# A change to a kernel

A Trainium2 kernel in raw Bass. Each change is traced through the code before it is run; then its result is given, and at the end why.

## The inputs

From the reference program:

~~~python
kernel_name = 'mk_xattn_ffn_d1_seqx_r2_2a6144'
~~~

The reference program's inputs, by name, type and shape:

~~~text
x: float32 [1, 4096, 512]
ctx_1024: float32 [1, 3202, 512]
L0_xattn_Wk: float32 [512, 512]
L0_xattn_Wv: float32 [512, 512]
L0_xattn_bv: float32 [512]
L0_xattn_Wq: float32 [512, 512]
L0_xattn_bq: float32 [512]
L0_xattn_Wo: float32 [512, 512]
L0_xattn_bo: float32 [512]
L0_ffn_w_router: float32 [512, 16]
L0_ffn_w_fc: float32 [16, 512, 256]
L0_ffn_w_gate: float32 [16, 512, 256]
L0_ffn_w_proj: float32 [16, 256, 512]
~~~

## The kernel

This version passes the check below. Parts that the changes do not touch are left out, as marked.

~~~python
from contextlib import ExitStack
import concourse.bass as bass
from concourse import mybir
ALU = mybir.AluOpType
ACT = mybir.ActivationFunctionType
AX_X = mybir.AxisListType.X
F32, F16, BF16, I32 = mybir.dt.float32, mybir.dt.float16, mybir.dt.bfloat16, mybir.dt.int32
P = 128
EPS = 1e-5
XN_S = 2.0 ** 10
W_S = 2.0 ** 10
CTX_S = 2.0 ** 7
# ... lines 13 to 22 left out
def build(nc, x, ctx_in, Wk, Wv, bv, Wq, bq, Wo, bo, w_router, w_fc, w_gate, w_proj, out):
    _, T, D = x.shape
    S = ctx_in.shape[1]
    E, _, H = w_fc.shape
    KT = D // P
    NT = T // P
# ... lines 29 to 32 left out
    CAP = 2 * T // E
    SM = float(D) ** -0.5
    assert D == 512 and 0 < TAIL <= 42 and CAP == 512 and NK == 3 * NG + 1 and H == 2 * P
# ... lines 36 to 38 left out
    q_dram = nc.dram_tensor("q_dram", [NT, KT, P, 2 * P], F16, kind="Internal").ap()
    x1_dram = nc.dram_tensor("x1_dram", [NT, P, D], F32, kind="Internal").ap()
    rows_dram = nc.dram_tensor("rows_dram", [T, 2 * D], F16, kind="Internal").ap()
    TW = 16
    tbl_dram = nc.dram_tensor("tbl_dram", [2 * E * CAP, TW], F32, kind="Internal").ap()
    eo_dram = nc.dram_tensor("eo_dram", [E * CAP, D], F32, kind="Internal").ap()
    with ExitStack() as whole:
        def sem(name):
            return whole.enter_context(nc.semaphore(name))
# ... lines 48 to 60 left out
        with ExitStack() as attn:
            S_PAD = -(-S // 16) * 16
            kT = sb("kT", [P, 2 * KT, S_PAD], F16, attn)
            vv = sb("vv", [P, NK, 2, D], F16, attn)
            v_tail = sb("v_tail", [3 * TAIL, D], F16, attn)
# ... lines 66 to 69 left out
def setup(nc, v):
    sb, sem = v["sb"], v["sem"]
    x_t, ctx2, q_dram, tbl_dram, TW = (v[n] for n in ("x_t", "ctx2", "q_dram", "tbl_dram", "TW"))
    Wk, Wv, bv, Wq, bq, Wo, bo = (v[n] for n in ("Wk", "Wv", "bv", "Wq", "bq", "Wo", "bo"))
    D, S, KT, NT, G4, NG, NK, TAIL, E, CAP = (v[n] for n in ("D", "S", "KT", "NT", "G4", "NG", "NK", "TAIL", "E", "CAP"))
    ident, nhalf, eps_c, bo_row, s_const = (v[n] for n in ("ident", "nhalf", "eps_c", "bo_row", "s_const"))
    kT, vv, v_tail = v["kT"], v["vv"], v["v_tail"]
    with ExitStack() as c:
        x_raw = sb("x_raw", [P, G4, D], F32, c)
        xs = sb("xs", [P, 2, D], F32, c)
        x16 = sb("x16", [P, 2, 2 * D], F16, c)
        c16 = sb("c16", [P, 2, 2 * D], F16, c)
        xnT = sb("xnT", [P, 2, 2 * KT, G4 * P], F16, c)
        q_f = sb("q_f", [P, 2, G4 * P], F32, c)
        q_st = sb("q_st", [P, 2, G4, 2, P], F16, c)
        m_w = sb("m_w", [P, KT, 2, D], F16, c)
        g_w = sb("g_w", [P, KT, 2, D], F16, c)
# ... lines 87 to 101 left out
        ZW = E * CAP * TW // P // 4
        zrow = sb("zrow", [P, ZW], F32, c)
        tail_f = sb("tail_f", [TAIL, D], F32, c)
        tail_hi = sb("tail_hi", [TAIL, D], F16, c)
        tail_lo = sb("tail_lo", [TAIL, D], F16, c)
# ... lines 107 to 149 left out
        with nc.Block() as block:
            @block.sync
            def _(sp):
# ... lines 153 to 180 left out
                def step(g, b, next_x, more_x, more_c):
                    for k in range(G4):
                        if k < 3:
                            sp.wait_ge(c_lo, 3 * g + k + 1)
                            if more_c:
                                load_c(3 * (g + 1) + k, k)
                            elif k == 0:
                                load_c(NK - 1, 0)
                            transpose_c(3 * g + k, k, (b + k) % 2)
                        elif not more_c:
                            sp.wait_ge(c_lo, NK)
                            transpose_c(NK - 1, 0, 0)
                        if k == 0 and (not isinstance(g, int) or g > 0):
                            store_q(g - 1, G4 - 1)
                        if next_x:
                            sp.wait_ge(x_lo, G4 * (g + 1) + k + 1)
                            if more_x:
                                load_x(G4 * (g + 2) + k, k)
                            transpose_x(k, 1 - b)
                        if k > 0:
                            store_q(g, k - 1)
                step(0, 0, True, True, True)
                with sp.Fori(1, NG - 3, 2) as g:
# ... lines 204 to 212 left out
            def _(pool):
# ... lines 214 to 232 left out
                def step(g, more_x, last_x):
                    for k in range(G4):
                        if more_x and not (last_x and k == G4 - 1):
                            deviation(G4 * (g + 1) + k + 1)
                        q_low(g, k)
                with pool.Fori(0, NG - 2) as g:
# ... lines 239 to 242 left out
            def _(act):
# ... lines 244 to 248 left out
                n_zero = P * ZW // TW
# ... lines 250 to 267 left out
                def q_float(g, k):
                    act.wait_ge(mm_pe, 2 * KT + G4 * g + k + 1)
                    if k >= 2 or not isinstance(g, int) or g > 0:
# ... lines 271 to 297 left out
                def step(g, b, more_x, last_x):
                    for k in range(G4):
                        if k < 2:
                            ctx_high(g, k + 1, (b + k + 1) % 2)
                        elif k == 3:
                            ctx_high(g + 1, 0, 1 - b)
                        if more_x and not (last_x and k == G4 - 1):
                            x_high(g + 1 if k < G4 - 1 else g + 2, (k + 1) % G4, (k + 1) % 2)
                        q_float(g, k)
                        if k > 0:
                            values_high(3 * g + k - 1, k - 1)
                step(0, 0, True, False)
                with act.Fori(1, NG - 3, 2) as g:
# ... lines 311 to 320 left out
            def _(dve):
# ... lines 322 to 382 left out
                def step(g, b, more_x, last_x):
                    for k in range(G4):
                        tile = more_x and not (last_x and k == G4 - 1)
                        n, slot = G4 * (g + 1) + k + 1, (k + 1) % G4
                        if tile:
                            stats(n, slot, 16 * (g + 2 if k < G4 - 1 else g + 3))
                        if k != 2:
                            c = k + 1 if k < 2 else k
                            ctx_low(3 * g + c, c % 3, (b + c) % 2)
                        if tile:
                            normed(n, slot)
                            x_low(n, slot % 2)
                        q_high(g, k)
                        if k > 0:
                            values_low(3 * g + k - 1, k - 1)
                step(0, 0, True, False)
                with dve.Fori(1, NG - 3, 2) as g:
# ... lines 400 to 406 left out
            def _(pe):
# ... lines 408 to 468 left out
                def step(g, b):
                    for k in range(G4):
                        q_mm(g, k, b)
                        if k > 0:
                            values(3 * g + k - 1, k - 1, g)
                step(0, 0)
                with pe.Fori(1, NG - 1, 2) as g:
# ... lines 476 to 479 left out
def wait_for(engine, semaphore, n):
    if not isinstance(n, int) or n > 0:
        engine.wait_ge(semaphore, n)
def attend(nc, v):
    sb, sem = v["sb"], v["sem"]
    x_t, q_dram, x1_dram, rows_dram, w_router = (v[n] for n in ("x_t", "q_dram", "x1_dram", "rows_dram", "w_router"))
    tbl_dram, TW = v["tbl_dram"], v["TW"]
    D, S, KT, NT, NK, TAIL, E, CAP, SM = (v[n] for n in ("D", "S", "KT", "NT", "NK", "TAIL", "E", "CAP", "SM"))
# ... lines 488 to 493 left out
    with ExitStack() as c_:
        def buf(name, shape, dt):
            return sb(name, shape, dt, c_)
        qt = buf("qt", [P, KT, 2 * P], F16)
        s_sb = buf("s_sb", [P, S], F32)
        p_sb = buf("p_sb", [P, S], F32)
        p_hl = buf("p_hl", [P, 2, NK * P], F16)
        pT = buf("pT", [P, 2, NK, P], F16)
# ... lines 502 to 507 left out
        th16 = buf("th16", [P, TAIL], F16)
        tail3 = buf("tail3", [P, 3, TAIL], F32)
        tailT = buf("tailT", [3 * TAIL, P], F16)
        x_in = buf("x_in", [P, D], F32)
# ... lines 512 to 514 left out
        row16 = buf("row16", [P, 2 * D], F16)
        xrT = buf("xrT", [P, 2 * KT, P], F16)
        w_r16 = buf("w_r16", [P, KT, 2, E], F16)
# ... lines 518 to 532 left out
        before = buf("before", [P, P], BF16)
# ... lines 534 to 542 left out
        tok_all = buf("tok_all", [P, NT, TW], F32)
        tok = buf("tok", [P, TW], F32)
# ... lines 545 to 586 left out
        with nc.Block() as block:
            @block.sync
            def _(sp):
                def load_q(t):
                    sp.dma_start(qt[:], q_dram[bass.ds(t, 1)].rearrange("a k p c -> p (a k) c")).then_inc(q_in, 16)
                def load_x(t):
                    sp.dma_start(x_in[:], x_t[bass.ds(t, 1)].rearrange("a p c -> p (a c)")).then_inc(x_ld, 16)
# ... lines 594 to 596 left out
                def store_rows(t):
                    sp.wait_ge(xs_lo, t + 1)
                    wait_for(sp, lg_pe, t)
                    if isinstance(t, int):
                        sp.dma_start_transpose(xrT[:], row16[:]).then_inc(xr_in, 16)
                    sp.dma_start(rows_dram[bass.ds(P * t, P), :], row16[:]).then_inc(r_out, 16)
                    if not isinstance(t, int):
# ... lines 604 to 618 left out
                def step(t, post, more):
                    transpose_p(t, True)
                    if post:
                        store_x1(t - 1)
                        store_rows(t - 1)
                    if more:
                        sp.wait_ge(sc_pe, NCH * (t + 2))
                        load_q(t + 2)
                step(0, False, True)
                step(1, True, True)
                with sp.Fori(2, NT - 2) as t:
# ... lines 630 to 638 left out
            def _(pool):
                pool.memset(before[:], 1.0).then_inc(a_const, 1)
# ... lines 641 to 648 left out
                pool.iota(tok_all[:], [[P, NT], [0, TW]], base=0, channel_multiplier=1,
                          allow_small_or_imprecise_dtypes=True).then_inc(a_const, 1)
                pool.wait_ge(a_const, 9)
                pool.affine_select(out=before[:], in_=before[:], compare_op=ALU.is_gt, fill=0.0, base=0,
                                   pattern=[[1, P]], channel_multiplier=-1).then_inc(a_const, 1)
                def add_bias(t):
                    pool.wait_ge(x_ld, 16 * (t + 1))
                    wait_for(pool, x1_rdy, t)
                    pool.tensor_tensor(xb[:], x_in[:], bo_row[:], ALU.add).then_inc(xb_rdy, 1)
# ... lines 658 to 662 left out
                def scatter(t):
# ... lines 664 to 670 left out
                    for k in range(2):
                        pool.indirect_dma_start(tbl_dram, bass.IndirectOffsetOnAxis(ap=idx[:, k:k + 1], axis=0),
                                                tok[:], None, bounds_check=2 * E * CAP - 1,
                                                oob_is_err=False).then_inc(scat, 16)
                def step(t):
                    deviation(t - 1)
                    add_bias(t)
                    scatter(t - 1)
                add_bias(0)
                step(1)
                with pool.Fori(2, NT) as t:
# ... lines 682 to 686 left out
            def _(act):
                def exponentials(t):
                    act.wait_ge(bias_rdy, t + 1)
                    if not isinstance(t, int) or t > 0:
# ... lines 691 to 707 left out
                def step(t, post, more):
                    if post:
                        rows_high(t - 1)
                    if more:
                        exponentials(t + 1)
                    if post:
                        router_sum(t - 1)
# ... lines 715 to 719 left out
                with act.Fori(2, NT - 1) as t:
# ... lines 721 to 726 left out
            def _(dve):
# ... lines 728 to 816 left out
                def step(t, post, more):
                    if post:
                        residual(t - 1)
                    inverse(t)
                    for c in range(NCH if more else 0):
                        evacuate(t + 1, c)
                        if c == 2:
                            if post:
                                normed(t - 1)
                                rows_low(t - 1)
                            tail_in(t)
                    if not more:
                        normed(t - 1)
                        rows_low(t - 1)
                        tail_in(t)
                    if more:
                        bias(t + 1)
                    if post:
                        route(t - 1)
                    if more:
                        low(t + 1)
                    if post:
                        place(t - 1)
# ... lines 840 to 849 left out
                with dve.Fori(2, NT - 1) as t:
# ... lines 851 to 860 left out
            def _(pe):
# ... lines 862 to 864 left out
                    wait_for(pe, sc_ev, NCH * t if c < 3 else NCH * t + c - 2)
                    for k in range(KT):
                        q_hi, q_lo = qt[:, k, 0:P], qt[:, k, P:2 * P]
                        lo, hi = 512 * c, 512 * c + width[c]
                        last = three_passes(pe, sc[c % 3][:, 0:width[c]], (q_hi, q_lo),
                                            (kT[:, k, lo:hi], kT[:, KT + k, lo:hi]), k == 0, k == KT - 1)
                    last.then_inc(sc_pe, 1)
                def tail_T(t):
                    pe.wait_ge(tail_rdy, t + 1)
                    wait_for(pe, tl_rdy, t)
                    pe.transpose(ps_l[0:3 * TAIL, 0:P], tail3[:].rearrange("p a k -> p (a k)"), ident[:]).then_inc(tl_pe, 1)
                def times_values(t, post, more):
                    wait_for(pe, x1_rdy, t)
                    pe.wait_ge(pT_in, 32 * (t + 1))
                    for k in range(NK):
                        three_passes(pe, acc[:], (pT[:, 0, k, :], pT[:, 1, k, :]), (vv[:, k, 0, :], vv[:, k, 1, :]),
                                     k == 0, False)
                        if post and not more and k == NK // 3:
                            logits(t - 1)
                        if post and k == (NK // 2 if more else NK - 4):
                            places(t - 1)
                    pe.wait_ge(tl_rdy, t + 1)
                    pe.matmul(acc[:], tailT[:], v_tail[:], start=False, stop=True).then_inc(pv_pe, 1)
                def logits(t):
                    pe.wait_ge(xr_in, 16 * (t + 1))
                    wait_for(pe, idx_rdy, t)
                    for k in range(KT):
                        pe.matmul(ps_m[:, 0:2 * E], xrT[:, k, :], w_r16[:, k].rearrange("p h e -> p (h e)"),
                                  start=(k == 0), stop=False)
                    for k in range(KT):
                        last = pe.matmul(ps_m[:, 0:E], xrT[:, KT + k, :], w_r16[:, k, 0, :],
                                         start=False, stop=(k == KT - 1))
                    last.then_inc(lg_pe, 1)
                def places(t):
                    pe.wait_ge(oh_rdy, t + 1)
                    pe.matmul(ps_m[:, 0:2 * E], before[:], oh[:].rearrange("p k e -> p (k e)"), start=True, stop=False)
                    pe.matmul(ps_m[:, 0:2 * E], ones_b[:], acc_oh[:].rearrange("p k e -> p (k e)"),
                              start=False, stop=True).then_inc(pos_pe, 1)
                def step(t, post, more):
                    for c in range(NCH if more else 0):
                        scores(t + 1, c)
                        if c == 1:
                            tail_T(t)
                    if not more:
                        tail_T(t)
                    if post and more:
                        logits(t - 1)
                    times_values(t, post, more)
                for c in range(NCH):
                    scores(0, c)
                pe.wait_ge(a_const, 10)
                pe.wait_ge(wr_lo, 1)
                step(0, False, True)
                step(1, True, True)
                with pe.Fori(2, NT - 1) as t:
                    step(t, True, True)
                step(NT - 1, True, False)
                logits(NT - 1)
                places(NT - 1)
                pe.wait_ge(idx_rdy, NT)
                pe.matmul(ps_t[:, 0:E], ones_b[:], acc_oh[:, 0, :], start=True, stop=True).then_inc(tot_pe, 1)
def experts(nc, v):
    sb, sem = v["sb"], v["sem"]
    w_fc, w_gate, w_proj, out_t = (v[n] for n in ("w_fc", "w_gate", "w_proj", "out_t"))
    x1_dram, rows_dram, eo_dram = (v[n] for n in ("x1_dram", "rows_dram", "eo_dram"))
    tbl_dram, TW, T, ident = v["tbl_dram"], v["TW"], v["T"], v["ident"]
    D, KT, NT, E, CAP, H = (v[n] for n in ("D", "KT", "NT", "E", "CAP", "H"))
    R12, PP, M12, SE, OH2, tot1 = (v[n] for n in ("R12", "PP", "M12", "SE", "OH2", "tot1"))
    J = CAP // P
    HT = H // P
    XT = NT // E
    SETS, PER = 4, 2
    with ExitStack() as c_:
        def buf(name, shape, dt):
            return sb(name, shape, dt, c_)
        x1s = buf("x1s", [P, NT, D], F32)
        crow = buf("crow", [P, NT, 2], F32)
        pw = buf("pw", [P, NT, 2], F32)
        ee = buf("ee", [P, NT, 2], F32)
        tmp2 = buf("tmp2", [P, NT, 2], F32)
# ... lines 945 to 957 stand in the diff
        raw_p = buf("raw_p", [P, HT, D], F32)
        wg = buf("wg", [P, 2, KT, 2, H], F16)
        wf = buf("wf", [P, 2, KT, 2, H], F16)
        wp = buf("wp", [P, 2, HT, 2, D], F16)
        th = buf("th", [P, HT, CAP], F32)
        hf = buf("hf", [P, HT, CAP], F32)
        hT = buf("hT", [P, 2, HT, 2, CAP], F16)
        o_sb = buf("o_sb", [P, J, D], F32)
# ... lines 966 to 971 stand in the diff
        tbl_in = sem("tbl_in")
        tbl_pe = sem("tbl_pe")
        grow_rdy = sem("grow_rdy")
        crow_rdy = sem("crow_rdy")
        pe2 = sem("pe2")
        d_rdy = sem("d_rdy")
        x1_in = sem("x1_in")
        gf_rdy = sem("gf_rdy")
        g0_in = [sem(f"g0_in{i}") for i in range(J)]
        g_in = sem("g_in")
        wg_in, wf_in, wp_in = sem("wg_in"), sem("wf_in"), sem("wp_in")
        wgh, wgl = sem("wgh"), sem("wgl")
        wph, wpl = sem("wph"), sem("wpl")
        x0_in = sem("x0_in")
        x_in = sem("x_in")
        u_pe = sem("u_pe")
        th_rdy = sem("th_rdy")
        h_rdy = sem("h_rdy")
        o_pe, o_ev = sem("o_pe"), sem("o_ev")
        o_out = [sem(f"o_out{i}") for i in range(J)]
        c_in = [sem(f"c_in{i}") for i in range(SETS)]
        c_use = sem("c_use")
        y_out = sem("y_out")
        with nc.Block() as block:
            @block.sync
            def _(sp):
                def load_gf(e):
                    sp.dma_start(raw_g[:], w_gate[bass.ds(e, 1)].rearrange("a (k p) h -> p (a k) h", p=P)).then_inc(wg_in, 16)
                    sp.dma_start(raw_f[:], w_fc[bass.ds(e, 1)].rearrange("a (k p) h -> p (a k) h", p=P)).then_inc(wf_in, 16)
                def load_p(e):
                    sp.dma_start(raw_p[:], w_proj[bass.ds(e, 1)].rearrange("a (k p) d -> p (a k) d", p=P)).then_inc(wp_in, 16)
                def store(e, j):
                    sp.wait_ge(o_ev, J * e + j + 1)
                    sp.dma_start(eo_dram[bass.ds(CAP * e + P * j, P), :], o_sb[:, j, :]).then_inc(o_out[j], 16)
                for h in range(2):
                    sp.dma_start(tbl[:, h, :], tbl_dram[h * E * CAP:(h + 1) * E * CAP].rearrange("(m c) w -> m (c w)", c=P))\
                      .then_inc(tbl_in, 16)
                load_gf(0)
                load_p(0)
                def load_x1(first):
# ... lines 1012 to 1018 stand in the diff
                        load_gf(e + 2)
                    elif more_p:
                        sp.wait_ge(u_pe, 4 * e)
                    if more_p:
                        sp.wait_ge(g_in, 16 * J * (e + 1))
                    load_x1(XT * e)
                    if more_p:
                        transpose_rows(1 - b)
                    if before:
                        for j in range(J):
                            store(e - 1, j)
                    if more_p:
                        sp.wait_ge(wpl, e + 1)
                        load_p(e + 1)
# ... lines 1033 to 1039 stand in the diff
                step(1, 1, True, True, True)
                with sp.Fori(1, E // 2 - 1) as m:
                    for b in range(2):
                        step(2 * m + b, b, True, True, True)
                step(E - 2, 0, True, False, True)
                step(E - 1, 1, True, False, False)
                for j in range(J):
                    store(E - 1, j)
                with sp.Fori(0, NT // PER) as n:
                    sp.wait_ge(c_use, n + 1)
                    sp.dma_start(out_t[bass.ds(PER * n, PER)].rearrange("n p d -> p n d"),
                                 x1s[:, bass.ds(PER * n, PER), :]).then_inc(y_out, 16)
                sp.wait_ge(y_out, 16 * (NT // PER))
            @block.gpsimd
            def _(pool):
# ... lines 1055 to 1065 stand in the diff
                    wait_for(pool, c_use, n - SETS + 1)
                    for j in range(PER):
                        for k in range(2):
                            pool.indirect_dma_start(got[:, n % SETS, 2 * j + k, :], None, eo_dram,
                                                    bass.IndirectOffsetOnAxis(ap=cidx[:, PER * n + j, k:k + 1], axis=0),
                                                    bounds_check=E * CAP - 1, oob_is_err=False).then_inc(c_in[n % SETS], 16)
                pool.wait_ge(grow_rdy, 1)
                for e in range(E):
                    gather(e)
                pool.wait_ge(crow_rdy, 1)
                for j in range(J):
                    pool.wait_ge(o_out[j], 16 * E)
                for n in range(NT // PER):
                    collect(n)
            @block.scalar
            def _(act):
                def gf_high(e, b):
                    wait_for(act, u_pe, 4 * (e - 1))
                    act.wait_ge(wg_in, 16 * (e + 1))
                    act.activation(wg[:, b, :, 0, :], raw_g[:], ACT.Copy, scale=W_S).then_inc(wgh, 1)
                    act.wait_ge(wf_in, 16 * (e + 1))
                    act.activation(wf[:, b, :, 0, :], raw_f[:], ACT.Copy, scale=W_S).then_inc(wgh, 1)
                def p_high(e, b):
                    wait_for(act, o_pe, J * (e - 1))
                    act.wait_ge(wp_in, 16 * (e + 1))
                    act.activation(wp[:, b, :, 0, :], raw_p[:], ACT.Copy, scale=W_S).then_inc(wph, 1)
                def gate_tanh(e, h):
                    act.wait_ge(u_pe, 4 * e + 2 * h + 1)
                    wait_for(act, h_rdy, 2 * e)
                    act.activation(th[:, h, :], pg[2 * h][:], ACT.Tanh, scale=0.5 / (XN_S * W_S)).then_inc(th_rdy, 1)
                def out_rows(e, j):
                    act.wait_ge(o_pe, J * e + j + 1)
                    wait_for(act, o_out[j], 16 * e)
                    act.activation(o_sb[:, j, :], po[j][:], ACT.Copy, scale=1.0 / (H_S * W_S)).then_inc(o_ev, 1)
                act.wait_ge(d_rdy, 1)
                act.activation(tmp2[:, :, 1], tmp2[:, :, 0], ACT.Exp).then_inc(pe2, 1)
                gf_high(0, 0)
                def step(e, b, down, more):
                    if more:
                        gf_high(e + 1, 1 - b)
                    gate_tanh(e, 0)
                    gate_tanh(e, 1)
                    p_high(e, b)
                    if down:
                        for j in range(J):
                            out_rows(e - 1, j)
                step(0, 0, False, True)
                step(1, 1, True, True)
                with act.Fori(1, E // 2 - 1) as m:
                    for b in range(2):
                        step(2 * m + b, b, True, True)
                step(E - 2, 0, True, True)
                step(E - 1, 1, True, False)
                for j in range(J):
                    out_rows(E - 1, j)
                act.wait_ge(o_ev, J * E)
            @block.vector
            def _(dve):
                def gf_low(e, b):
                    for raw, w, n in ((raw_g, wg, 1), (raw_f, wf, 2)):
                        dve.wait_ge(wgh, 2 * e + n)
                        dve.scalar_tensor_tensor(out=w[:, b, :, 1, :], in0=raw[:], scalar=W_S, in1=w[:, b, :, 0, :],
                                                 op0=ALU.mult, op1=ALU.subtract).then_inc(wgl, 1)
                def p_low(e, b):
                    dve.wait_ge(wph, e + 1)
                    dve.scalar_tensor_tensor(out=wp[:, b, :, 1, :], in0=raw_p[:], scalar=W_S, in1=wp[:, b, :, 0, :],
                                             op0=ALU.mult, op1=ALU.subtract).then_inc(wpl, 1)
                def hidden(e, h, b):
                    dve.wait_ge(th_rdy, 2 * e + h + 1)
                    dve.scalar_tensor_tensor(out=hf[:, h, :], in0=th[:, h, :], scalar=1.0, in1=pg[2 * h][:],
                                             op0=ALU.add, op1=ALU.mult)
                    dve.drain()
                    dve.wait_ge(u_pe, 4 * e + 2 * h + 2)
                    dve.scalar_tensor_tensor(out=hf[:, h, :], in0=pg[2 * h + 1][:], scalar=0.5 * H_S / (XN_S * W_S) ** 2,
                                             in1=hf[:, h, :], op0=ALU.mult, op1=ALU.mult)
                    dve.drain()
                    wait_for(dve, o_pe, J * (e - 1))
                    dve.tensor_copy(hT[:, b, h, 0, :], hf[:, h, :])
                    dve.drain()
                    dve.tensor_tensor(hT[:, b, h, 1, :], hf[:, h, :], hT[:, b, h, 0, :], ALU.subtract).then_inc(h_rdy, 1)
                dve.wait_ge(e_const, 1)
                dve.tensor_tensor(cmp[:], rr[:], tot1[:].unsqueeze(2).to_broadcast([P, E, J]), ALU.is_ge)
                dve.wait_ge(tbl_pe, 1)
                lower = pg[0][:, 0:E * J].rearrange("p (e j) -> p e j", j=J)
                dve.tensor_copy(up_t[:], pg[0][:, E * J:2 * E * J])
                dve.drain()
                dve.tensor_tensor(grow[:], up_t[:].rearrange("p (e j) -> p e j", j=J), lower, ALU.subtract)
                dve.drain()
                dve.tensor_tensor(cmp[:], cmp[:], grow[:], ALU.mult)
                dve.drain()
                dve.tensor_tensor(gidx[:], cmp[:], lower, ALU.add).then_inc(grow_rdy, 1)
                dve.tensor_tensor(tmp2[:, :, 0], M12[:, :, 1], M12[:, :, 0], ALU.subtract).then_inc(d_rdy, 1)
                gf_low(0, 0)
                dve.tensor_scalar(ee[:], R12[:], -float(CAP), float(E * CAP), ALU.mult, ALU.add)
                dve.tensor_scalar(t1m[:], tot1[:], float(CAP - 1), None, ALU.min)
                dve.drain()
                dve.tensor_tensor(sel2[:], OH2[:], t1m[:].unsqueeze(1).to_broadcast([P, NT, E]), ALU.mult)
                dve.drain()
                dve.reduce_sum(tsel[:], sel2[:], AX_X)
                dve.scalar_tensor_tensor(out=crow[:, :, 0], in0=PP[:, :, 0], scalar=float(CAP - 1), in1=ee[:, :, 0],
                                         op0=ALU.min, op1=ALU.add)
                dve.tensor_scalar(crow[:, :, 1], PP[:, :, 1], -1.0, float(CAP - 1), ALU.mult, ALU.add)
                dve.drain()
                dve.tensor_tensor(crow[:, :, 1], crow[:, :, 1], tsel[:], ALU.max)
                dve.reciprocal(pw[:, :, 0], SE[:])
                dve.wait_ge(pe2, 1)
                dve.drain()
                dve.tensor_tensor(crow[:, :, 1], crow[:, :, 1], ee[:, :, 1], ALU.add)
                dve.tensor_tensor(pw[:, :, 1], tmp2[:, :, 1], pw[:, :, 0], ALU.mult)
                dve.drain()
                dve.tensor_copy(cidx[:], crow[:]).then_inc(crow_rdy, 1)
                def step(e, b, more):
                    if more:
                        gf_low(e + 1, 1 - b)
                    hidden(e, 0, b)
                    hidden(e, 1, b)
                    p_low(e, b)
                for b in range(2):
                    step(b, b, True)
                with dve.Fori(1, E // 2 - 1) as m:
                    for b in range(2):
                        step(2 * m + b, b, True)
                step(E - 2, 0, True)
                step(E - 1, 1, False)
                dve.wait_ge(x1_in, 16 * E)
                with dve.Fori(0, NT // (PER * SETS)) as m:
                    for i in range(SETS):
                        n = SETS * m + i
                        dve.tensor_copy(cw[:, i, :], pw[:, bass.ds(PER * n, PER), :].rearrange("p n k -> p (n k)"))
                        dve.drain()
                        dve.wait_ge(c_in[i], 2 * PER * 16 * (m + 1))
                        for q in range(2):
                            for j in range(PER):
                                y = x1s[:, bass.ds(PER * n + j, 1), :].rearrange("p a d -> p (a d)")
                                last = dve.scalar_tensor_tensor(out=y, in0=got[:, i, 2 * j + q, :],
                                                                scalar=cw[:, i, 2 * j + q:2 * j + q + 1], in1=y,
                                                                op0=ALU.mult, op1=ALU.add)
                            if q == 0:
                                dve.drain()
                        last.then_inc(c_use, 1)
            @block.tensor
            def _(pe):
                def up(e, u, b):
                    h, w = u // 2, (wg, wf)[u % 2]
                    if u == 0:
                        if isinstance(e, int) and e == 0:
                            pe.wait_ge(x0_in, 16 * J)
                        wait_for(pe, x_in, 16 * e)
                        pe.wait_ge(wgl, 2 * (e + 1))
                        wait_for(pe, h_rdy, 2 * e)
                    for k in range(KT):
                        last = three_passes(pe, pg[u][:].rearrange("p (j c) -> p j c", c=P),
                                            (w[:, b, k, 0, h * P:(h + 1) * P], w[:, b, k, 1, h * P:(h + 1) * P]),
                                            (xT[:, b, :, 0, k, :], xT[:, b, :, 1, k, :]), k == 0, k == KT - 1)
                    last.then_inc(u_pe, 1)
                def down(e, j, b):
                    if j == 0:
                        pe.wait_ge(h_rdy, 2 * (e + 1))
                        pe.wait_ge(wpl, e + 1)
                    wait_for(pe, o_ev, J * (e - 1) + j + 1)
                    for k in range(HT):
                        last = three_passes(pe, po[j][:],
                                            (hT[:, b, k, 0, j * P:(j + 1) * P], hT[:, b, k, 1, j * P:(j + 1) * P]),
                                            (wp[:, b, k, 0, :], wp[:, b, k, 1, :]), k == 0, k == HT - 1)
                    last.then_inc(o_pe, 1)
                def step(e, b, before):
                    for u in range(4):
                        up(e, u, b)
                    if before:
                        for j in range(J):
                            down(e - 1, j, 1 - b)
                pe.wait_ge(tbl_in, 32)
                for h in range(2):
                    last = pe.transpose(pg[0][:, h * E * J:(h + 1) * E * J],
                                        tbl[:, h, :].rearrange("m (c w) -> m c w", w=TW)[:, :, 0], ident[0:E * J, 0:E * J])
                last.then_inc(tbl_pe, 1)
                pe.wait_ge(grow_rdy, 1)
                step(0, 0, False)
                step(1, 1, True)
                with pe.Fori(1, E // 2 - 1) as m:
                    for b in range(2):
                        step(2 * m + b, b, True)
                step(E - 2, 0, True)
                step(E - 1, 1, True)
                for j in range(J):
                    down(E - 1, j, 1)
_INS = ["x", "ctx_1024", "L0_xattn_Wk", "L0_xattn_Wv", "L0_xattn_bv", "L0_xattn_Wq", "L0_xattn_bq", "L0_xattn_Wo",
        "L0_xattn_bo", "L0_ffn_w_router", "L0_ffn_w_fc", "L0_ffn_w_gate", "L0_ffn_w_proj"]
def kernel(**inputs):
    import numpy as _np
    import concourse.bacc as _bacc
    from concourse import mybir as _mybir
    from concourse.bass_utils import run_bass_kernel_spmd as _run
    nc = _bacc.Bacc("TRN2", target_bir_lowering=False, num_devices=1)
    arrays, args = {}, []
    for name in _INS:
        a = _np.ascontiguousarray(inputs[name])
        arrays[f"in_{name}_dram"] = a
        args.append(nc.dram_tensor(f"in_{name}_dram", a.shape, _mybir.dt.from_np(a.dtype), kind="ExternalInput").ap())
    out = nc.dram_tensor("out_0_dram", inputs["x"].shape, _mybir.dt.float32, kind="ExternalOutput").ap()
    build(nc, *args, out)
    r = _run(nc, [arrays], core_ids=[0])
    return r.results[0]["out_0_dram"]
~~~

## The check

Each version is built for the chip and then run in the instruction-level simulator with its race detector on. The run must end, and the outputs must be finite and agree with the reference within bounds. A version can fail by a data race, a semaphore race, a deadlock, NaN or inf, wrong values, a read of memory that it has not written, or a refusal by the build. The simulator fills memory that was never written with NaN and refuses most reads of bytes that still belong to an earlier tile. The race detector takes semaphore waits and drains, with what follows from them, as order. Queue order serves between TensorE's matmuls and transposes, except in the row-tile case below; on another engine it does not order a compute instruction's write after an earlier compute instruction's read, whatever the distance. It also counts as data races, when nothing orders them, two engines on one PSUM bank and 32-partition quadrant, reads included; two matmuls from different row tiles of one tiling mode into one bank and quadrant; and two Pool instructions in which different Q7 cores both read or both write the same 16 partitions, the cores being counted from each operand's start partition. A wait on an engine's compute instruction covers its earlier compute instructions. Most reads of SBUF or PSUM bytes last written under another tensor's name are refused, padding included.

## Change 1, to the kernel above

~~~diff
--- before.py
+++ after.py
@@ -945,13 +945,12 @@
         sel2 = buf("sel2", [P, NT, E], F32)
         t1m = buf("t1m", [P, E], F32)
         tsel = buf("tsel", [P, NT], F32)
-        tbl = buf("tbl", [E * J, 2, P * TW], F32)
         up_t = buf("up_t", [P, E * J], F32)
         rr = buf("rr", [P, E, J], F32)
         cmp = buf("cmp", [P, E, J], F32)
         grow = buf("grow", [P, E, J], F32)
         gidx = buf("gidx", [P, E, J], I32)
-        rows = buf("rows", [P, J * 2 * D], F16)
+        rows = buf("rows", [P, 2, J * 2 * D], F16)
         xT = buf("xTe", [P, 2, J, 2, KT, P], F16)
         raw_g = buf("raw_g", [P, KT, H], F32)
         raw_f = buf("raw_f", [P, KT, H], F32)
@@ -966,6 +965,8 @@
         cidx = buf("cidx", [P, NT, 2], I32)
         cw = buf("cw", [P, SETS, PER * 2], F32)
         got = buf("got", [P, SETS, PER * 2, D], F32)
+        assert PER * 2 * D == P * TW
+        tbl = got[0:E * J, 0:2].rearrange("m h a d -> m h (a d)")
         pg = [c_.enter_context(nc.psum_tensor(f"pg{i}", [P, 512], F32)) for i in range(4)]
         po = [c_.enter_context(nc.psum_tensor(f"po{i}", [P, 512], F32)) for i in range(4)]
         e_const = sem("e_const")
@@ -1012,7 +1013,7 @@
                     sp.dma_start(x1s[:, bass.ds(first, XT), :],
                                  x1_dram[bass.ds(first, XT)].rearrange("n p d -> p n d")).then_inc(x1_in, 16)
                 def transpose_rows(b):
-                    sp.dma_start_transpose(xT[:, b].rearrange("p j h k c -> p (j h k) c"), rows[:]).then_inc(x_in, 16)
+                    sp.dma_start_transpose(xT[:, b].rearrange("p j h k c -> p (j h k) c"), rows[:, b]).then_inc(x_in, 16)
                 def step(e, b, before, more_gf, more_p):
                     if more_gf:
                         sp.wait_ge(wgl, 2 * (e + 2))
@@ -1033,7 +1034,7 @@
                 for j in range(J):
                     sp.wait_ge(g0_in[j], 16)
                     sp.dma_start_transpose(xT[:, 0, j].rearrange("p h k c -> p (h k) c"),
-                                           rows[:, 2 * D * j:2 * D * (j + 1)]).then_inc(x0_in, 16)
+                                           rows[:, 0, 2 * D * j:2 * D * (j + 1)]).then_inc(x0_in, 16)
                 sp.wait_ge(wgl, 2)
                 load_gf(1)
                 step(0, 0, False, True, True)
@@ -1055,11 +1056,11 @@
                 pool.iota(rr[:], [[0, E], [P, J]], base=0, channel_multiplier=1,
                           allow_small_or_imprecise_dtypes=True).then_inc(e_const, 1)
                 def gather(e):
-                    if e == 1:
+                    if e == 2:
                         pool.wait_ge(x0_in, 16 * J)
-                    wait_for(pool, x_in, 16 * (e - 1))
+                    wait_for(pool, x_in, 16 * (e - 2))
                     for j in range(J):
-                        pool.indirect_dma_start(rows[:, 2 * D * j:2 * D * (j + 1)], None, rows_dram,
+                        pool.indirect_dma_start(rows[:, e % 2, 2 * D * j:2 * D * (j + 1)], None, rows_dram,
                                                 bass.IndirectOffsetOnAxis(ap=gidx[:, e, j:j + 1], axis=0),
                                                 bounds_check=T - 1, oob_is_err=False).then_inc(g0_in[j] if e == 0 else g_in, 16)
                 def collect(n):
~~~

### Trace

1. The hunks in order.
   - Buffers: the separate `tbl` [E*J, 2, P*TW] F32 goes, and `rows` grows from [P, J*2*D] to [P, 2, J*2*D] F16.
   - After `got`: an assertion, and `tbl` becomes a view of `got[0:E*J, 0:2]`.
   - `transpose_rows(b)`: the source becomes `rows[:, b]`.
   - The transposes for expert 0: the source becomes slot 0 of `rows`.
   - `gather(e)`: the x0_in wait moves from e == 1 to e == 2, the x_in wait falls from 16*(e-1) to 16*(e-2), and the destination becomes `rows[:, e % 2, ...]`. Semaphores touched: x0_in, x_in, and g_in through the changed timing.

2. Space. J = CAP/P = 4 and D = 512, so one `rows` slot is 4*2*512*2 = 8192 bytes per partition, which is the growth. The removed `tbl` held 2*2048*4 = 16384 bytes per partition. The total falls by 8 KiB. This closes.

3. Shape of the view. PER*2*D = 2*2*512 = 2048 and P*TW = 128*16 = 2048, so the assertion holds. `got` is [P, 4, 4, 512]. The slice [E*J, 2, 4, 512] with (a d) merged gives [E*J, 2, 2048], as before. Inside one set the four rows of 512 are contiguous, so the merge has one step. The partition dimension stays dim 0 and starts at partition 0, so the DMA from SP and the PE read remain legal.

4. Can `collect` overwrite table bytes that are still needed? SP writes `tbl[:, h, :]` and increments tbl_in. PE waits with `pe.wait_ge(tbl_in, 32)`, which is the full sum of the two loads, then transposes both halves; the second carries tbl_pe. DVE waits `tbl_pe, 1`, then produces gidx with grow_rdy and later cidx with crow_rdy. Pool waits `grow_rdy, 1` and `crow_rdy, 1` before `collect(0)`. The chain load, PE read, DVE, Pool is complete, so `pool.wait_ge(grow_rdy, 1)` already orders the overwrite. The table's bytes are written and read under the name `got`, and PE reads only partitions 0 to E*J-1, which the loads fill. DVE reads `got` only after `c_in[i]` reaches 2*PER*16*(m+1) = 64*(m+1), by which time all four gathers of the set have rewritten it.

5. Slot parity. Gather 0 writes slot 0, gather 1 slot 1, gather 2 slot 0. `step(e, b, ...)` runs with b = e % 2 and calls `transpose_rows(1 - b)` for expert e+1: step 0 reads slot 1, step 1 reads slot 0, step E-2 (b = 0) reads slot 1 for expert E-1, which is odd. The xT slot uses the same index, as before. Parities agree.

6. Is a slot overwritten while its transpose still reads it? The transposes for expert 0 raise x0_in to 16*J = 64. The transpose for expert n >= 1 raises x_in to 16*n, one DMA each. Gather 2 reuses slot 0 after x0_in >= 64, while `wait_for(pool, x_in, 0)` emits nothing. Gather 3 reuses slot 1 after x_in >= 16, the transpose of expert 1. Gather 4 needs the transpose of expert 2 and waits 32. Gather E-1 waits 16*(E-3). Each write after read is ordered. Gather 1 has no wait and needs none, since slot 1 has no earlier reader in this block.

7. Is the read after write still covered? SP waits `sp.wait_ge(g_in, 16 * J * (e + 1))` before `transpose_rows(1 - b)`. Gather 0 counts on g0_in[j], so g_in should be 64 for gather 1, 128 for gather 2, and so on. At step 0 the wait is 64.

8. Which increments can arrive before that wait passes? In the old code gather 2 waited x_in >= 16, which is the completion of the transpose of expert 1, and SP issues that transpose only after g_in >= 64. So when gather 2 was issued, all of gather 1 had landed, and the wait for 64 could be met only by gather 1's four DMAs.

9. In the new code Pool issues gather 0, gather 1, waits x0_in >= 64, and issues gather 2. The x0_in transposes depend on `g0_in[j]` only, which says nothing about gather 1. Pool has no wait on g_in. Gather 1 (four DMAs, up to 64 increments) and gather 2 (four DMAs, another 64) can therefore be in flight together on one semaphore.

10. Does SP reach its wait too late for this to matter? After issuing the x0 transposes, SP does `sp.wait_ge(wgl, 2)`, `load_gf(1)`, then in step 0 waits wgl >= 4, loads, and waits g_in >= 64. Nothing in this chain waits on gather 1. The wgl increments come from DVE's `gf_low`, which depends on weights and u_pe; u_pe for expert 0 follows x0_in. No link leads to g_in. Late arrival by timing alone would not be an order.

11. Does the Pool queue order the completions? The Trainium skill's DMA page states that the 16 engines finish independently, that nothing orders DMAs across them, and that two DMAs in flight sharing a semaphore let early completions of the later one fill the earlier one's count; it asks for one semaphore per in-flight slot. Example: gather 1 has 60 of its 64 increments, one DMA's last four engines still missing, and four early engines of gather 2 add 4. g_in is 64, SP passes, and the transpose reads slot 1 with parts of it still being written.

12. Middle trip. In step e = 5, SP waits 64*6 = 384 for gather 6. Gather 7 needs only x_in >= 80, the transpose of expert 5, which SP issued in step 4. Gathers 6 and 7 may overlap, and the same mix arises. Last trip: in step E-2 the wait is 64*(E-1), equal to all increments of gathers 1 to E-1, so that one alone is exact.

13. Other waits. `x0_in` at Pool is the full sum of four transposes. The x_in increments come from one transpose at a time, since each is preceded by SP's own gating; PE's wait on x_in at 16*e is unchanged. Could transposes of consecutive experts be in flight together now? The transpose for e+1 in step e follows `sp.wait_ge(wgl, 2 * (e + 2))` or u_pe >= 4*e. The first needs gf_low(e+1), whose raw weights reach wg through `gf_high(e + 1)` after u_pe >= 4*e. u_pe = 4*e means expert e-1 is done in PE, with no demand on x_in for e. In the old code, gather e+1 itself waited for x_in >= 16*e and so g_in supplied that order. Now gather e+1 waits only x_in >= 16*(e-1). The x_in waits may thus also be open to two transposes in flight. That second mix rests on the same lost wait.

14. Deadlock is not introduced: Pool's waits only become weaker, and each names a count that the earlier schedule reached.

15. Weighing. The alias of `tbl` and the slot reuse close by named lines. The shared counter g_in does not: the wait for 64 in step 0 can be met by increments of gather 1 and gather 2 together. The resulting unordered transpose against gather 1 is also a data race, but its root and first appearance is the wait that different increments can meet. With values probably right on many schedules, the race detector is expected to report a semaphore race on g_in.

Verdict before the run: it fails with a semaphore race (chance of passing: 5 in 100).

### Result

The version failed with a semaphore race.

~~~text
SemaphoreRace: SP (I-3877) waits for semaphore $206 g_in >= 64, which can be met by Pool (I-4131) (incremented it to 16), Pool (I-4134) (incremented it to 32), Pool (I-4137) (incremented it to 48), Pool (I-4140) (incremented it to 64) and also by Pool (I-4144) (incremented it to 80), Pool (I-4147) (incremented it to 96), Pool (I-4150) (incremented it to 112), Pool (I-4153) (incremented it to 128): on hardware the wait may pass after either.
~~~

## Trying a fix

Steps 8 and 9 found it: SP I-3877 is step 0's wait for g_in >= 64; Pool I-4131 to I-4140 are gather 1, I-4144 to I-4153 gather 2. Gathers need mutual order on g_in; step 13's x_in mix needs the same between transposes.

~~~diff
--- before.py
+++ after.py
@@ -1023,4 +1023,5 @@
                     if more_p:
                         sp.wait_ge(g_in, 16 * J * (e + 1))
+                        wait_for(sp, x_in, 16 * e)
                     load_x1(XT * e)
                     if more_p:
@@ -1060,4 +1061,5 @@
                         pool.wait_ge(x0_in, 16 * J)
                     wait_for(pool, x_in, 16 * (e - 2))
+                    wait_for(pool, g_in, 16 * J * (e - 1))
                     for j in range(J):
                         pool.indirect_dma_start(rows[:, e % 2, 2 * D * j:2 * D * (j + 1)], None, rows_dram,
~~~

Gather 2 now waits for g_in >= 64, all of gather 1, so its increments follow those SP counts. Transpose e+1 follows x_in >= 16*e, making the PE and Pool counts exact. Both new waits name work already issued, so no cycle appears. No buffer or semaphore is added, and both slots of rows stay. The remaining risk is a fault elsewhere, perhaps around the tbl view, that the first report hid; it looks small. Chance of passing: 91 in 100.

The patched version passed the check.

The run confirms that the patched version is free of the reported race; it was not run on a chip. Neither new wait was tested alone, so the need for the SP wait rests on the code. The patch cures the fault with more order than needed: it gives up two gathers in flight together, while gather e+1 can still overlap transpose e. A semaphore per slot for g_in and x_in, with recounted waits, would by the code let two gathers stay in flight together.

## Why change 1 failed

The deciding rule is that of step 11: engines finish independently, so DMAs in flight on one semaphore can fill each other's counts. Before the change, each later gather waited for the previous expert's transpose, and SP issued that transpose only after its g_in wait had passed. That one x_in wait kept the gathers apart, and through them the transposes. A chip could thus transpose `rows[:, 1]` before gather 1 has landed (not run).

The trace in hindsight. Steps 8, 9 and 11 decided it and hold.

Step 6 is false in "Each write after read is ordered": expert 2's transpose needs g_in >= 128 and wgl >= 6, which leads back to u_pe >= 4, but not expert 1's completion. Both transposes may thus add to x_in, and gather 3's wait for 16 can pass on a mix.

Step 10's "depends on weights and u_pe" is false for wgl >= 4: `gf_high(1, ...)` waits u_pe for 0, so no wait is emitted. Its conclusion holds.

Step 13's "one transpose at a time" is false, as its own later lines show. That second fault is real by the code but absent from the message. The patched version removes it with `wait_for(sp, x_in, 16 * e)`.

Step 15's "the slot reuse close by named lines" is false for the same reason: gather 3's reuse of slot 1 rests on that ambiguous x_in wait. The `tbl` alias does close.

The failing result settles the g_in doubt only.

To carry over. When double buffering loosens the wait that kept DMA groups apart, recheck every semaphore those groups share: the old wait may also have been what kept one counter unambiguous, for the gathers and for the transposes behind them.
